# A change to a kernel

A Trainium2 kernel in raw Bass. Each change is traced through the code before it is run; then its result is given, and at the end why.

## The inputs

From the reference program:

~~~python
kernel_name = 'mk_adaln_d1_jaxref_r4_91c680'
~~~

The reference program's inputs, by name, type and shape:

~~~text
L0_attn_x: float32 [16, 512, 256]
L0_attn_Wq: float32 [512, 256]
L0_attn_Wkv_down: float32 [64, 256]
L0_attn_Wk_up: float32 [512, 64]
L0_attn_Wv_up: float32 [512, 64]
L0_attn_Wo: float32 [256, 512]
L0_ffn_Wr: float32 [256, 8]
L0_ffn_br: float32 [8]
L0_ffn_W1: float32 [8, 256, 1024]
L0_ffn_b1: float32 [8, 1024]
L0_ffn_W2: float32 [8, 1024, 256]
L0_ffn_b2: float32 [8, 256]
L0_ffn_gamma: float32 [256]
L0_ffn_beta: float32 [256]
L0_ffn_token_mask: int32 [4, 512]
L0_c: float32 [16, 256]
L0_wmod: float32 [256, 1536]
~~~

## The kernel

This version passes the check below. Parts that the changes do not touch are left out, as marked.

~~~python
from contextlib import ExitStack
import concourse.bass as bass
from concourse import mybir
F32, F32R = mybir.dt.float32, mybir.dt.float32r
U32, I32 = mybir.dt.uint32, mybir.dt.int32
ALU, ACT, AX = mybir.AluOpType, mybir.ActivationFunctionType, mybir.AxisListType
P = 128
NB, T, D = 16, 512, 256
H, R = 8, 64
KC = D // P
TC = T // P
NT = NB * T
NCH = NT // P
E, F = 8, 1024
CAP = -(-NT * 5 // (E * 4))
BLK = 256
# ... lines 17 to 19 left out
class Stream:
    def __init__(self, sem, per, step, base):
        self.sem, self.per, self.step, self.base = sem, per, step, base
    def done(self, ins):
        ins.then_inc(self.sem, self.step)
    def wait(self, eng, b, k):
        value = b * (self.per * self.step) + (k + 1) * self.step + self.base
        if not isinstance(value, int) or value > self.base:
            eng.wait_ge(self.sem, value)
def start(eng, streams):
    for stream in streams:
        if stream.base:
            eng.sem_inc(stream.sem, stream.base)
# ... lines 33 to 36 left out
        self.sem, self.parity = sem, parity
    def done(self, ins):
        ins.then_inc(self.sem, 16)
    def wait(self, eng, b):
        eng.wait_ge(self.sem, b * 8 + (16 - 8 * self.parity))
class Chain:
    def __init__(self, eng, sem):
        self.eng, self.sem, self.n = eng, sem, 0
# ... lines 45 to 48 left out
def hi_lo_matmul(eng, out, lhs, rhs, first=True, last=True):
    eng.matmul(out, lhs[0], rhs[0], start=first, stop=False)
    eng.matmul(out, lhs[0], rhs[1], start=False, stop=False)
    return eng.matmul(out, lhs[1], rhs[0], start=False, stop=last)
def rsqrt_and_shift(dve, mv, v, y, t, nmr):
    newton = [
        lambda: dve.tensor_tensor(t, y, y, ALU.mult),
        lambda: dve.scalar_tensor_tensor(out=t, in0=t, scalar=-0.5, in1=v, op0=ALU.mult, op1=ALU.mult),
        lambda: dve.scalar_tensor_tensor(out=y, in0=t, scalar=1.5, in1=y, op0=ALU.add, op1=ALU.mult)]
    return [
        lambda: dve.tensor_scalar(v, mv[:, :, 1], EPS, None, ALU.add),
        lambda: dve.tensor_scalar(t.bitcast(U32), v.bitcast(U32), 1, None, ALU.logical_shift_right),
        lambda: dve.tensor_scalar(y.bitcast(U32), t.bitcast(U32), -1.0, float(RSQRT_SEED), ALU.mult, ALU.add),
        *newton, *newton, *newton,
        lambda: dve.scalar_tensor_tensor(out=nmr, in0=mv[:, :, 0], scalar=-1.0, in1=y, op0=ALU.mult, op1=ALU.mult)]
def build_program(nc, ap, out):
    top = ExitStack()
    with top:
        def sb(name, shape, dt=F32, ctx=top):
            return ctx.enter_context(nc.sbuf_tensor(name, shape, dt))
        def sem(name, ctx=top):
            return ctx.enter_context(nc.semaphore(name))
        PS = top.enter_context(nc.psum_tensor("PS", [P, 8, 512], F32))
        h2_dram = nc.dram_tensor("h2_rows", [NT + P, D], F32).ap()
        acc_dram = nc.dram_tensor("acc_rows", [NT + P, D], F32).ap()
        mod_dram = nc.dram_tensor("mod_rows", [NB, 5, D], F32).ap()
        ktab_dram = nc.dram_tensor("key_rows", [NT + P, E], F32).ap()
        m = dict(ktab_dram=ktab_dram, PS=PS, h2_dram=h2_dram, acc_dram=acc_dram, mod_dram=mod_dram)
        m["X1"] = sb("X1", [P, NCH, D])
        m["IDENT"] = sb("IDENT", [P, P])
        m["LOGITS"] = sb("LOGITS", [P, NCH, E])
        with ExitStack() as attn:
            def sba(name, shape, dt=F32):
                return sb(name, shape, dt, attn)
            for k, shape, dt in (
                    ("AH", [P, KC, H * R], F32R), ("AL", [P, KC, H * R], F32R),
                    ("DH", [P, KC, 2 * R], F32R), ("DL", [P, KC, 2 * R], F32R),
                    ("GH", [P, H // 2, D], F32R), ("GL", [P, H // 2, D], F32R),
                    ("WR", [P, KC, E], F32), ("BR", [P, E], F32),
                    ("SA", [P, KC, NB], F32), ("CA1", [P, KC, NB], F32)):
# ... lines 89 to 98 left out
def setup(nc, ap, m, sem):
    PS, IDENT = m["PS"], m["IDENT"]
    with ExitStack() as ctx:
        def sb(name, shape, dt=F32):
            return ctx.enter_context(nc.sbuf_tensor(name, shape, dt))
        C = sb("C", [NB, D]); SG = sb("SG", [NB, D]); ST = sb("STc", [P, KC, NB])
        WM = sb("WM", [P, KC, 6 * D])
        WQ = sb("WQ", [R, H, D]); WK = sb("WK", [R, H, R]); WV = sb("WV", [R, H, R])
        WO = sb("WO", [P, KC, H * R]); WOT = sb("WOT", [R, H, D]); WD = sb("WD", [R, D])
        GB = sb("GBs", [NB, 2, D])
        MR = sb("MR", [NB, 5, D])
        MA = sb("MA", [NB, 2, D]); ZERO = sb("ZERO", [P, D])
        s_in, s_w, s_id, s_out = (sem(x) for x in ("s_in", "s_w", "s_id", "s_setout"))
# ... lines 112 to 114 left out
        silu_ps = PS[:, 0, 0:KC * NB].rearrange("p (k b) -> p k b", k=KC)
        modt_ps = PS[:, 1, 0:4 * NB].rearrange("p (j b) -> p j b", j=4)
        wdt_ps = PS[:, 2, 0:KC * R].rearrange("p (k r) -> p k r", k=KC)
        with nc.Block() as block:
            @block.sync
            def _(sp):
                sp.dma_start(C[:, :], ap["L0_c"]).then_inc(s_in, 16)
                sp.dma_start(WM[:, :, :], ap["L0_wmod"].rearrange("(k p) n -> p k n", p=P)).then_inc(s_in, 16)
                for j, name in enumerate(("L0_ffn_gamma", "L0_ffn_beta")):
                    sp.dma_start(GB[:, j, :], ap[name].partition_broadcast(NB)).then_inc(s_in, 16)
# ... lines 125 to 139 left out
            def _(pool):
                pool.memset(IDENT[:, :], 0.0).then_inc(s_id, 1)
                pool.wait_ge(s_id, 1)
                pool.affine_select(out=IDENT[:, :], in_=IDENT[:, :], compare_op=ALU.not_equal, fill=1.0, base=0,
# ... lines 144 to 146 left out
            def _(act):
                act.wait_ge(s_in, 64)
# ... lines 149 to 153 left out
                for k in range(KC):
                    act.activation(m["AH"][:, k, :], PS[:, 3 + k, :], ACT.Copy, scale=float(R) ** -0.5).then_inc(s_act, 1)
# ... lines 156 to 160 left out
                for j in range(4):
                    for odd in range(2):
                        act.activation(m["GH"][odd * R:(odd + 1) * R, j, :], PS[0:R, j, odd * D:(odd + 1) * D],
# ... lines 164 to 166 left out
            def _(pe):
                pe.wait_ge(s_id, 2)
                pe.wait_ge(s_act, SILU)
                for k in range(KC):
                    last = pe.transpose(silu_ps[:, k, :], SG[:, k * P:(k + 1) * P], IDENT[0:NB, 0:NB])
                last.then_inc(s_pe, 1)
                pe.wait_ge(s_dve, 1)
                for j in range(3):
                    for k in range(KC):
                        last = pe.matmul(PS[0:NB, 5 + j, :], ST[:, k, :], WM[:, k, j * 512:(j + 1) * 512],
                                         start=(k == 0), stop=(k == KC - 1))
                last.then_inc(s_pe, 1)
                for j in range(4):
                    for k in range(KC):
                        last = pe.matmul(modt_ps[:, j, :], WM[:, k, j * P:(j + 1) * P], ST[:, k, :],
                                         start=(k == 0), stop=(k == KC - 1))
                last.then_inc(s_pe, 1)
                pe.wait_ge(s_w, 16 * 7)
                for k in range(KC):
                    last = pe.transpose(wdt_ps[:, k, :], WD[:, k * P:(k + 1) * P], IDENT[0:R, 0:R])
                last.then_inc(s_pe, 1)
                for k in range(KC):
                    for h in range(H):
                        last = pe.matmul(PS[:, 3 + k, h * R:(h + 1) * R], WQ[:, h, k * P:(k + 1) * P], WK[:, h, :],
                                         start=True, stop=True)
                last.then_inc(s_pe, 1)
# ... lines 193 to 195 left out
                for h in range(H):
                    for k in range(KC):
                        last = pe.transpose(PS[0:R, 4 + h // 2, (h % 2) * D + k * P:(h % 2) * D + (k + 1) * P],
                                            WO[:, k, h * R:(h + 1) * R], IDENT[:, :])
                last.then_inc(s_pe, 1)
                pe.wait_ge(s_act, WOT_DONE)
                for h in range(H):
                    last = pe.matmul(PS[0:R, h // 2, (h % 2) * D:(h % 2 + 1) * D], WV[:, h, :], WOT[:, h, :],
                                     start=True, stop=True)
                last.then_inc(s_pe, 1)
            @block.vector
            def _(dve):
# ... lines 208 to 212 left out
                chain(dve.tensor_scalar(m["CA1"][:, :, :], modt_ps[:, 2:4, :], 1.0, None, ALU.add))
                for j, src in enumerate((PS[0:NB, 6, 0:D], PS[0:NB, 7, D:2 * D])):
                    sign, g = MA[:, j, :], MR[:, 4 * j, :]
                    chain(dve.tensor_scalar(sign, src, 0.0, 2.0, ALU.is_ge, ALU.mult))
                    chain(dve.tensor_scalar(sign, sign, -1.0, None, ALU.add))
                    chain(dve.tensor_tensor(g, src, sign, ALU.mult))
                    chain(dve.scalar_tensor_tensor(out=g, in0=g, scalar=0.25, in1=sign, op0=ALU.max, op1=ALU.mult))
                chain(dve.tensor_scalar(MR[:, 1, :], PS[0:NB, 7, 0:D], 1.0, None, ALU.add))
                chain(dve.tensor_copy(MR[:, 2, :], PS[0:NB, 6, D:2 * D]))
# ... lines 222 to 226 left out
                for k in range(KC):
                    chain(dve.scalar_tensor_tensor(out=m["AL"][:, k, :], in0=PS[:, 3 + k, :], scalar=float(R) ** -0.5,
                                                   in1=m["AH"][:, k, :].bitcast(F32), op0=ALU.mult,
                                                   op1=ALU.subtract))
                chain(dve.tensor_tensor(MR[:, 3, :], MR[:, 4, :], GB[:, 1, :], ALU.mult))
                dve.tensor_tensor(MR[:, 4, :], MR[:, 4, :], GB[:, 0, :], ALU.mult).then_inc(s_mr, 1)
                dve.wait_ge(s_act, GH_DONE)
                for j in range(4):
                    for odd in range(2):
                        chain(dve.tensor_tensor(m["GL"][odd * R:(odd + 1) * R, j, :], PS[0:R, j, odd * D:(odd + 1) * D],
                                                m["GH"][odd * R:(odd + 1) * R, j, :].bitcast(F32), ALU.subtract))
def attention(nc, ap, m, sem, sb):
    PS, IDENT, X1, LOGITS = m["PS"], m["IDENT"], m["X1"], m["LOGITS"]
    AH, AL, DH, DL, GH, GL, WR, BR = (m[k] for k in ("AH", "AL", "DH", "DL", "GH", "GL", "WR", "BR"))
    x_rows = ap["L0_attn_x"].rearrange("b (c p) n -> p (b c) n", p=P)
    NHI, NLO = sb("NHI", [P, KC, T], F32R), sb("NLO", [P, KC, T], F32R)
    MODB = sb("MODB", [P, 4, D])
# ... lines 244 to 250 left out
    XH, XL = sb("XH", [P, H // 2, T], F32R), sb("XL", [P, H // 2, T], F32R)
    XN1, LTF, H2 = sb("XN1", [P, TC, D]), sb("LTF", [P, T]), sb("H2", [P, TC, D])
# ... lines 253 to 255 left out
    YT, GATE = sb("YT", [P, 2, D]), sb("GATE", [P, 16])
    norm = [dict(s6=sb(f"s6_{j}", [P, TC, 6]), mv=sb(f"mv_{j}", [P, TC, 2]), v=sb(f"v_{j}", [P, TC]),
                 y=sb(f"y_{j}", [P, TC]), t=sb(f"t_{j}", [P, TC]), nmr=sb(f"nmr_{j}", [P, TC])) for j in range(2)]
    streams = []
    def S(name, per, step=1, base=1):
        streams.append(Stream(sem(name), per, step, base))
        return streams[-1]
    s_st, s_mx, s_pv = S("st", UNITS), S("mx", UNITS), S("pv", UNITS)
# ... lines 264 to 300 left out
    def exists(b):
        return not isinstance(b, int) or 0 <= b < NB
# ... lines 303 to 318 left out
    def batches(eng, body, looped=NB - 4):
        for b in (-2, -1, 0):
            body(b, b % 2)
        with eng.Fori(0, looped // 2) as i:
            for j in range(2):
                body(i * 2 + (1 + j), (1 + j) % 2)
        for b in range(1 + looped, NB + 1):
            body(b, b % 2)
    with nc.Block() as block:
        @block.sync
        def _(sp):
            def load_x(b, par, row):
                sp.dma_start(X1[:, bass.ds(row, TC), :], x_rows[:, bass.ds(row, TC), :]
                             ).then_inc(s_xin[par].sem, 16)
            def body(b, par):
# ... lines 334 to 337 left out
                elif exists(b + 3):
                    row = snap(sp, (b + 3) * TC)
                    s_norm[0].wait(sp, b + 1, 2 * TC - 1)
                    load_x(b + 3, 1 - par, row)
                for n in range(UNITS):
# ... lines 343 to 348 left out
                    if n == 31 and exists(b):
                        row = snap(sp, b + 0)
                        s_gbb.wait(sp, b - 1, TC - 1)
                        sp.dma_start(MODB[:, :, :], m["mod_dram"][bass.ds(row, 1), 0:4, :].rearrange("a j n -> (a j) n").partition_broadcast(P)
# ... lines 353 to 355 left out
        def _(pool):
# ... lines 357 to 360 left out
            start(pool, streams)
            def body(b, par):
                for n in range(UNITS):
# ... lines 364 to 370 left out
                    if exists(pb):
                        if 18 <= n < 26:
                            c = (n - 18) // 2
                            if n % 2 == 0:
                                s_xn2.wait(pool, pb, c)
                                s_hmul.done(pool.tensor_tensor(H2[:, c, :], H2[:, c, :], MODB[:, 1, :], ALU.mult))
                            else:
                                s_hmul.wait(pool, pb, c)
                                s_hadd.done(pool.tensor_tensor(H2[:, c, :], H2[:, c, :], MODB[:, 2, :], ALU.add))
                        if 26 <= n < 30:
                            c = n - 26
                            x = X1[:, bass.ds(pb * TC + c, 1), :].rearrange("p c n -> p (c n)")
                            s_gbb.done(pool.tensor_tensor(x, x, MODB[:, 3, :], ALU.add))
            batches(pool, body)
        @block.scalar
        def _(act):
            def body(b, par):
                for n in range(UNITS):
# ... lines 389 to 395 left out
                    for job in JOBS.get(n, []):
# ... lines 397 to 421 left out
                        elif kind == "n1t":
# ... lines 423 to 425 left out
                            s_nf.done(act.activation(NF[:, idx, :], bank, ACT.Identity,
                                                     bias=m["SA"][:, idx, bass.ds(jb, 1)], scale=m["CA1"][:, idx, bass.ds(jb, 1)]))
                        elif kind == "h2t":
# ... lines 429 to 432 left out
                            s_h2c.done(act.activation(H2T[:, idx, :, :], bank[:, 0:D].rearrange("p (k n) -> p k n", k=KC),
                                                      ACT.Copy))
                    if n == 30 and exists(b - 1):
                        row = snap(act, (b - 1) * T)
                        s_hadd.wait(act, b - 1, TC - 1)
                        for dram in (m["h2_dram"], m["acc_dram"]):
                            rows = dram[bass.ds(row, T), :].rearrange("(c p) n -> p c n", p=P)
                            s_h2out.done(act.dma_start(rows, H2[:, :, :]))
                    if n < 4 and exists(b + 1):
# ... lines 442 to 444 left out
                        s_xn1.done(act.activation(XN1[:, c, :], X1[:, bass.ds((b + 1) * TC + c, 1), :].rearrange("p c n -> p (c n)"),
                                                  ACT.Identity, scale=norm[0]["y"][:, c:c + 1], bias=norm[0]["nmr"][:, c:c + 1]))
                    if n in (17, 18) and exists(b - 1):
                        for c in (2 * n - 34, 2 * n - 33):
# ... lines 449 to 451 left out
                            s_xn2.done(act.activation(H2[:, c, :], X1[:, bass.ds((b - 1) * TC + c, 1), :].rearrange("p c n -> p (c n)"),
                                                      ACT.Identity, scale=norm[1]["y"][:, c:c + 1], bias=norm[1]["nmr"][:, c:c + 1]))
# ... lines 454 to 460 left out
            s_h2out.wait(act, NB - 1, 1)
        @block.vector
        def _(dve):
            def gate(which, c):
                dve.memset(GATE[:, which * 8 + c:which * 8 + c + 1], 0.0)
            def norm_stats(which, nb, chunks):
                w, st = norm[which], s_norm[which]
                if chunks[0] == 0:
                    st.wait(dve, nb, -1)
                gate(which, chunks[0])
                for c in chunks:
                    st.done(dve.bn_stats(w["s6"][:, c, :], X1[:, bass.ds(nb * TC + c, 1), :].rearrange("p c n -> p (c n)")))
                st.wait(dve, nb, 2 * chunks[0] + len(chunks) - 1)
                gate(which, 4 + chunks[0])
                for c in chunks:
                    st.done(dve.bn_aggr(w["mv"][:, c, :], w["s6"][:, c, :]))
            pending = []
            def step():
                if pending:
                    pending.pop(0)()
            def norm_scale(which, nb):
                w, st = norm[which], s_norm[which]
                def queue(k, issue):
                    def go():
                        if k == 2 * TC:
                            (s_xn1, s_xn2)[which].wait(dve, nb - 1, TC - 1)
                        st.wait(dve, nb, k - 1)
                        st.done(issue())
                    pending.append(go)
                for k, issue in enumerate(rsqrt_and_shift(dve, w["mv"][:, :, :], *(w[x][:, :] for x in ("v", "y", "t", "nmr")))):
                    queue(2 * TC + k, issue)
            def normalise(b, n, place):
# ... lines 493 to 504 left out
                elif (part, place) == (1, 1):
                    s_x.wait(dve, xb, 4 * h + 1)
                    s_x.done(dve.transpose(RECT[:, :], RDEN[:, :].unsqueeze(2).broadcast_to([R, T // 32, 32])))
                elif (part, place) == (2, 0):
# ... lines 509 to 512 left out
                    s_x.done(dve.tensor_tensor(XF[odd * R:(odd + 1) * R, p % 2, :], bank[0:R, :], RECT[:, :], ALU.mult))
            def body(b, par):
                pb, pp, nb = b - 1, 1 - par, b + 2
                for n in range(UNITS):
                    normalise(b, n, 0)
                    step()
# ... lines 519 to 526 left out
                    step()
# ... lines 528 to 532 left out
                    for job in [x for x in ORDER if (at_slot(x) + LAG[x[0]]) % UNITS == n]:
# ... lines 534 to 549 left out
                        elif kind == "proj":
# ... lines 551 to 553 left out
                            s_y.done(dve.tensor_tensor(YT[:, idx % 2, :], bank[:, 0:D], MODB[:, 0, :], ALU.mult))
                            s_y.wait(dve, jb, idx)
                            x = X1[:, bass.ds(jb * TC + idx, 1), :].rearrange("p c n -> p (c n)")
                            s_x1.done(dve.tensor_tensor(x, YT[:, idx % 2, :], x, ALU.add))
# ... lines 558 to 573 left out
                        elif kind == "lg":
                            s_lg.wait(dve, jb, idx)
                            s_lgc.done(dve.tensor_tensor(
                                LOGITS[:, bass.ds(jb * TC, TC), :], bank[:, 0:TC * E].rearrange("p (c e) -> p c e", c=TC),
                                BR[:, :].unsqueeze(1).broadcast_to([P, TC, E]), ALU.add))
                    step()
# ... lines 580 to 587 left out
                    step()
            batches(dve, body)
        @block.tensor
        def _(pe):
            pe.wait_ge(s_const, 5)
            def body(b, par):
                for n in range(UNITS):
# ... lines 595 to 612 left out
                    for job in JOBS.get(n, []):
# ... lines 614 to 623 left out
                        elif kind == "q":
                            s_nhl.wait(pe, jb, 3)
                            cols = slice(2 * idx * R, 2 * (idx + 1) * R)
                            for k in range(KC):
                                last = hi_lo_matmul(pe, bank, (AH[:, k, cols], AL[:, k, cols]),
                                                    (NHI[:, k, :], NLO[:, k, :]), k == 0, k == KC - 1)
                            s_q.done(last)
                        elif kind == "lat":
                            s_nhl.wait(pe, jb, 3)
                            for k in range(KC):
                                last = hi_lo_matmul(pe, bank, (DH[:, k, :], DL[:, k, :]),
                                                    (NHI[:, k, :], NLO[:, k, :]), k == 0, k == KC - 1)
                            s_lat.done(last)
                        elif kind == "vt":
                            s_latc.wait(pe, jb, 2)
                            for c in range(TC):
                                last = pe.transpose(bank[:, c * P:(c + 1) * P], LTF[:, c * P:(c + 1) * P], IDENT[:, :])
                            s_vt.done(last)
                        elif kind == "n1t":
                            s_xn1.wait(pe, jb, TC - 1)
                            for c in range(TC):
                                last = pe.transpose(bank[:, c * P:(c + 1) * P], XN1[:, c, idx * P:(idx + 1) * P], IDENT[:, :])
                            s_n1t.done(last)
                        elif kind == "proj":
# ... lines 648 to 650 left out
                            for p in range(H // 2):
                                last = hi_lo_matmul(pe, bank[:, 0:D], (XH[:, p, rows], XL[:, p, rows]),
                                                    (GH[:, p, :], GL[:, p, :]), p == 0, p == H // 2 - 1)
                            s_proj.done(last)
                        elif kind == "h2t":
                            s_hadd.wait(pe, jb, idx)
                            for k in range(KC):
                                last = pe.transpose(bank[:, k * P:(k + 1) * P], H2[:, idx, k * P:(k + 1) * P], IDENT[:, :])
                            s_h2t.done(last)
                        elif kind == "lg":
                            s_h2c.wait(pe, jb, TC - 1)
                            for c in range(TC):
                                for k in range(KC):
                                    last = pe.matmul(bank[:, c * E:(c + 1) * E], H2T[:, c, k, :], WR[:, k, :],
                                                     start=(k == 0), stop=(k == KC - 1))
                            s_lg.done(last)
# ... lines 667 to 673 left out
                        bank = pv_bank(h)
                        pe.matmul(bank, V1[:, vp, c, :], PH[:, u % 4, :], start=(c == 0), stop=False)
                        pe.matmul(bank, V2[:, vp, c, :], PH[:, u % 4, :], start=False, stop=False)
                        s_plo.wait(pe, tb, u)
                        s_pv.done(pe.matmul(bank, V1[:, vp, c, :], PL[:, u % 4, :], start=False, stop=(c == TC - 1)))
            batches(pe, body)
def route(nc, ap, m, sem, sb):
    PS, IDENT, LOGITS = m["PS"], m["IDENT"], m["LOGITS"]
    NS = NCH // TC
# ... lines 683 to 688 stand in the diff
    RANK8 = sb("RANK8", [P, E])
    KT, JUNK, GT, EQT, SEL, SCAN, DST, ZT = (sb(x, [P, T]) for x in ("KT", "JUNK", "GT", "EQT", "SEL", "SCAN", "DST", "ZT"))
    DIFF, DIFM = sb("DIFF", [P, P], I32), sb("DIFM", [P, P], I32)
    SAME, LOWER, ONES = sb("SAME", [P, P]), sb("LOWER", [P, P]), sb("ONES", [P, P])
    BITU, BITF = sb("BITU", [P, 31], U32), sb("BITF", [P, 31])
    CAND, OFF = sb("CAND", [P, 1], U32), sb("OFF", [P, 1], U32)
    CNT = sb("CNT", [P, 8])
    ECOLI, ECOL = sb("ECOLI", [P, 1], I32), sb("ECOL", [P, 1])
    D1, D12 = sb("D1", [P, NCH]), sb("D12", [P, 2, NCH])
# ... lines 698 to 704 stand in the diff
    s_pool, s_dve, s_exp, s_key, s_tab = (sem(x) for x in ("s_rpool", "s_rdve", "s_rexp", "s_rkey", "s_rtab"))
    s_kt, s_sum, s_cnt, s_tot, s_dt = (sem(x) for x in ("s_rkt", "s_rsum", "s_rcnt", "s_rtot", "s_rdt"))
    s_ob, s_oa, s_mm, s_list, s_nb, s_dd = (sem(x) for x in ("s_rob", "s_roa", "s_rmm", "s_rlist", "s_rnb", "s_rdd"))
    s_db, s_ab, s_oe = sem("s_rdb"), sem("s_rab"), sem("s_roe")
    STEP = 5
    NBITS = 30
    POOL_CONSTS, MASKS_DONE = 7 + 2 * NBITS + 4, 3
    kt_ps = PS[:, 0, :]
    cnt_ps, off_ps, tot_ps = PS[:, 1, 0:1], PS[:, 2, 0:1], PS[:, 3, 0:1]
    dt_ps = PS[:, 4, :]
    list_ps, nb_ps = PS[:, 5, 0:SLOTC], PS[:, 6, 0:E]
    def by_expert(x):
        return x.unsqueeze(2).broadcast_to([P, NCH, E])
    with nc.Block() as block:
        @block.gpsimd
        def _(pool):
# ... lines 721 to 725 left out
            link(pool.iota(RANK8[:, :], pattern=[[-1, E]], base=E, channel_multiplier=0, allow_small_or_imprecise_dtypes=True))
            link(pool.iota(DIFF[:, :], pattern=[[1, P]], base=P, channel_multiplier=-1))
            link(pool.iota(ECOLI[:, :], pattern=[[0, 1]], base=0, channel_multiplier=1))
            link(pool.iota(IOT[:, :], pattern=[[1, P]], base=0, channel_multiplier=0, allow_small_or_imprecise_dtypes=True))
            link(pool.iota(SPARE[:, :], pattern=[[0, 1]], base=NT + 1, channel_multiplier=1, allow_small_or_imprecise_dtypes=True))
            for j in range(2):
                link(pool.iota(TOK1[:, j, :].rearrange("p (a b) -> p a b", a=TC), pattern=[[P, TC], [TC * P, NS]], base=1,
                               channel_multiplier=1, allow_small_or_imprecise_dtypes=True))
            for k in range(NBITS):
                pool.memset(BITU[:, k:k + 1], 1 << (NBITS - 1 - k)).then_inc(s_pool, 1)
                pool.memset(BITF[:, k:k + 1], float(1 << (NBITS - 1 - k))).then_inc(s_pool, 1)
            pool.memset(BITU[:, NBITS:], 0).then_inc(s_pool, 1)
# ... lines 738 to 748 stand in the diff
            act.activation(EX[:, :], DEN[:, :], ACT.Exp).then_inc(s_exp, 1)
            act.wait_ge(s_kt, 1)
            act.activation(KT[:, :], kt_ps, ACT.Copy).then_inc(s_exp, 1)
        @block.sync
        def _(sp):
            sp.wait_ge(s_key, TC)
            rows = ktab[0:NT, :].rearrange("(c q p) e -> q p c e", p=P, q=TC)
            for q in range(TC):
                sp.dma_start(rows[q], KEY[:, q, :, :]).then_inc(s_tab, 16)
            sp.wait_ge(s_pool, POOL_CONSTS)
            sp.dma_start(ktab[NT:NT + P, :], ZP[:, 0:E]).then_inc(s_tab, 16)
            sp.wait_ge(s_tab, 16 * (TC + 1))
        @block.tensor
        def _(pe):
            pe.wait_ge(s_key, TC)
            for q in range(TC):
                last = pe.transpose(kt_ps[:, q * P:(q + 1) * P], KEY[:, q, :, :].rearrange("p c e -> p (c e)"), IDENT[:, :])
            last.then_inc(s_kt, 1)
            pe.wait_ge(s_dve, MASKS_DONE)
            with pe.Fori(0, NBITS) as i:
                pe.wait_ge(s_cnt, i + 1)
                pe.matmul(cnt_ps, SAME[:, :], CNT[:, 0:1], start=True, stop=True).then_inc(s_sum, 1)
            pe.wait_ge(s_tot, 1)
            pe.matmul(tot_ps, SAME[:, :], CNT[:, 1:2], start=True, stop=True)
            pe.matmul(off_ps, LOWER[:, :], CNT[:, 2:3], start=True, stop=True).then_inc(s_sum, 1)
            pe.wait_ge(s_tot, 2)
            pe.matmul(tot_ps, SAME[:, :], CNT[:, 3:4], start=True, stop=True)
            pe.matmul(off_ps, LOWER[:, :], CNT[:, 3:4], start=True, stop=True).then_inc(s_sum, 1)
            pe.wait_ge(s_tot, 3)
            for q in range(TC):
                last = pe.transpose(dt_ps[:, q * P:(q + 1) * P], DST[:, q * P:(q + 1) * P], IDENT[:, :])
# ... lines 780 to 792 stand in the diff
            n = [0]
            def link(ins):
                ins.then_inc(s_dve, 1)
                n[0] += 1
                dve.wait_ge(s_dve, n[0])
            dve.wait_ge(s_pool, 7)
            link(dve.tensor_scalar(DIFM[:, :], DIFF[:, :], E - 1, None, ALU.bitwise_and))
            link(dve.tensor_scalar(SAME[:, :], DIFM[:, :], 0.0, None, ALU.is_equal))
            link(dve.scalar_tensor_tensor(out=LOWER[:, :], in0=DIFF[:, :], scalar=float(P), in1=SAME[:, :],
                                          op0=ALU.is_gt, op1=ALU.mult))
            rank8 = RANK8[:, :].unsqueeze(1).broadcast_to([P, NCH, E])
            link(dve.tensor_reduce(M1[:, :], LOGITS[:, :, :], AX.X, ALU.max))
            link(dve.tensor_tensor(EQ[:, :, :], LOGITS[:, :, :], by_expert(M1[:, :]), ALU.is_equal))
            link(dve.tensor_tensor(EQ[:, :, :], EQ[:, :, :], rank8, ALU.mult))
            link(dve.tensor_reduce(I1[:, :], EQ[:, :, :], AX.X, ALU.max))
            link(dve.tensor_tensor(OH1[:, :, :], rank8, by_expert(I1[:, :]), ALU.is_equal))
            link(dve.scalar_tensor_tensor(out=L2[:, :, :], in0=OH1[:, :, :], scalar=-3.0e38, in1=LOGITS[:, :, :],
                                          op0=ALU.mult, op1=ALU.add))
# ... lines 811 to 813 left out
            link(dve.tensor_tensor(EQ[:, :, :], L2[:, :, :], by_expert(M2[:, :]), ALU.is_equal))
            link(dve.tensor_tensor(EQ[:, :, :], EQ[:, :, :], rank8, ALU.mult))
            link(dve.tensor_reduce(I2[:, :], EQ[:, :, :], AX.X, ALU.max))
            link(dve.tensor_tensor(OH2[:, :, :], rank8, by_expert(I2[:, :]), ALU.is_equal))
            dve.wait_ge(s_exp, 1)
            link(dve.tensor_scalar(DEN[:, :], EX[:, :], 1.0, None, ALU.add))
            link(dve.reciprocal(W1[:, :], DEN[:, :]))
            link(dve.tensor_tensor(W2[:, :], EX[:, :], W1[:, :], ALU.mult))
            link(dve.tensor_tensor(EQ[:, :, :], OH1[:, :, :], OH2[:, :, :], ALU.add))
            link(dve.tensor_tensor(OH1[:, :, :], OH1[:, :, :], by_expert(W1[:, :]), ALU.mult))
            link(dve.tensor_tensor(OH2[:, :, :], OH2[:, :, :], by_expert(W2[:, :]), ALU.mult))
            link(dve.tensor_tensor(OH1[:, :, :], OH1[:, :, :], OH2[:, :, :], ALU.add))
            for q in range(TC):
                dve.scalar_tensor_tensor(out=KEY[:, q, :, :], in0=EQ[:, q::TC, :], scalar=-1.0, in1=OH1[:, q::TC, :],
                                         op0=ALU.add, op1=ALU.add).then_inc(s_key, 1)
# ... lines 829 to 831 left out
            with dve.Fori(0, NBITS // STEP) as i:
                for r in range(STEP):
                    bit = i * STEP + r
                    dve.wait_ge(s_db, bit + 1)
                    dve.tensor_scalar(JUNK[:, :], KT[:, :], CAND[:, :].bitcast(F32), None, ALU.is_ge, ALU.add,
                                      accum_out=CNT[:, 0:1]).then_inc(s_cnt, 1)
                    dve.wait_ge(s_sum, bit + 1)
                    dve.tensor_scalar(OFF[:, :], cnt_ps, float(CAP), BITF[:, bass.ds(bit, 1)], ALU.is_lt, ALU.mult).then_inc(s_ab, 1)
                    dve.wait_ge(s_ab, bit + 1)
                    dve.scalar_tensor_tensor(out=CAND[:, :], in0=CAND[:, :], scalar=OFF[:, :], in1=BITU[:, bass.ds(bit + 1, 1)],
# ... lines 842 to 844 left out
            link(dve.tensor_scalar(GT[:, :], KT[:, :], thr, None, ALU.is_gt, ALU.add, accum_out=CNT[:, 1:2]))
            link(dve.tensor_scalar(EQT[:, :], KT[:, :], thr, None, ALU.is_equal, ALU.add, accum_out=CNT[:, 2:3]))
            dve.sem_inc(s_tot, 1)
            link(dve.tensor_tensor_scan(SCAN[:, :], EQT[:, :], ZT[:, :], 0.0, ALU.add, ALU.add))
            link(dve.tensor_scalar(ECOLI[:, :], ECOLI[:, :], E - 1, None, ALU.bitwise_and))
            link(dve.tensor_scalar(ECOL[:, :], ECOLI[:, :], float(CAP), float(-1 - BIG), ALU.mult, ALU.add))
            dve.wait_ge(s_sum, NBITS + 1)
            link(dve.tensor_scalar(CNT[:, 4:5], tot_ps, -1.0, float(CAP), ALU.mult, ALU.add))
            link(dve.tensor_tensor(CNT[:, 4:5], CNT[:, 4:5], off_ps, ALU.subtract))
            link(dve.scalar_tensor_tensor(out=SEL[:, :], in0=SCAN[:, :], scalar=CNT[:, 4:5], in1=EQT[:, :],
                                          op0=ALU.is_le, op1=ALU.mult))
            link(dve.tensor_tensor(SEL[:, :], SEL[:, :], GT[:, :], ALU.add))
            link(dve.tensor_reduce(CNT[:, 3:4], SEL[:, :], AX.X, ALU.add))
            dve.sem_inc(s_tot, 1)
            link(dve.tensor_tensor_scan(SCAN[:, :], SEL[:, :], ZT[:, :], 0.0, ALU.add, ALU.add))
            dve.wait_ge(s_sum, NBITS + 2)
            link(dve.tensor_tensor(CNT[:, 5:6], ECOL[:, :], off_ps, ALU.add))
            link(dve.scalar_tensor_tensor(out=DST[:, :], in0=SCAN[:, :], scalar=CNT[:, 5:6], in1=SEL[:, :],
                                          op0=ALU.add, op1=ALU.mult))
            link(dve.tensor_scalar(CNT[:, 6:7], tot_ps, 0.0, None, ALU.is_gt))
            for j in range(1, -(-CAP // BLK)):
                link(dve.scalar_tensor_tensor(out=CNT[:, 6:7], in0=tot_ps, scalar=float(j * BLK), in1=CNT[:, 6:7],
                                              op0=ALU.is_gt, op1=ALU.add))
            link(dve.tensor_scalar(NBD[:, :], IDENT[:, 0:E], CNT[:, 6:7], None, ALU.mult))
# ... lines 869 to 874 left out
            link(dve.tensor_tensor_scan(cum, nb, z, 0.0, ALU.add, ALU.add))
            link(dve.tensor_tensor_scan(cua, act_, z, 0.0, ALU.add, ALU.add))
            link(dve.tensor_tensor(cum, cum, nb, ALU.subtract))
            link(dve.tensor_tensor(cua, cua, act_, ALU.subtract))
            for j, row in enumerate((nb, cum, cua)):
                link(dve.tensor_copy(m["INFO"][:, j * E:(j + 1) * E], row))
            dve.wait_ge(s_dt, 1)
            by_tok = dt_ps.rearrange("p (n e) -> p n e", e=E)
            link(dve.tensor_reduce(D12[:, 0, :], by_tok, AX.X, ALU.min))
            link(dve.tensor_tensor(EQ[:, :, :], by_tok, by_expert(D12[:, 0, :]), ALU.is_equal))
            link(dve.scalar_tensor_tensor(out=EQ[:, :, :], in0=EQ[:, :, :], scalar=float(BIG), in1=by_tok,
                                          op0=ALU.mult, op1=ALU.add))
            link(dve.tensor_reduce(D12[:, 1, :], EQ[:, :, :], AX.X, ALU.min))
            link(dve.tensor_scalar(DI[:, :], D12[:, :, :].rearrange("p j n -> p (j n)"), float(BIG), None, ALU.add))
            link(dve.tensor_scalar(AI[:, :], DI[:, :], 7, None, ALU.logical_shift_right))
            link(dve.tensor_scalar(BI[:, :], DI[:, :], P - 1, None, ALU.bitwise_and))
# ... lines 891 to 904 stand in the diff
def experts(nc, ap, m, sem, sb):
    PS, IDENT, IDX, INFO = m["PS"], m["IDENT"], m["IDX"], m["INFO"]
    FC, BT = F // P, BLK // P
    MAXB = CAP // BLK
    GATES_USED = 4 + BT
    assert CAP % BLK == 0
    W1F, W2F = sb("W1F", [P, KC, F]), sb("W2F", [P, FC, D])
    W1H, W1L = sb("W1H", [P, KC, F], F32R), sb("W1L", [P, KC, F], F32R)
    W2H, W2L = sb("W2H", [P, FC, D], F32R), sb("W2L", [P, FC, D], F32R)
    B1R, B1, B2 = sb("B1R", [E * FC, P]), sb("B1", [P, E * FC]), sb("B2", [P, E, D])
    XG, GK, TOKG, TOKS = sb("XG", [P, BT, D]), sb("GK", [P, BT, E]), sb("TOKG", [P, BT], U32), sb("TOKS", [P, BT], U32)
    XTH, XTL = sb("XTH", [P, KC, BLK], F32R), sb("XTL", [P, KC, BLK], F32R)
    HF, HH, HL = sb("HF", [P, 4, BLK]), sb("HH", [P, 4, BLK], F32R), sb("HL", [P, 4, BLK], F32R)
    YS, GATES, GATE = sb("YS", [P, BT, D]), sb("GATES", [P, BT]), sb("GATEp", [P, GATES_USED + 1])
    streams = []
    def S(name, per, step=1, base=1):
        streams.append(Stream(sem(name), per, step, base))
        return streams[-1]
# ... lines 923 to 933 left out
    def y_bank(t):
        return PS[:, 5 + t, 0:D]
    def each(eng, expert, block):
        with eng.Fori(0, E) as e:
            nb = eng.value_load(INFO[0:1, bass.ds(e, 1)], min_val=0, max_val=MAXB)
            g0 = eng.value_load(INFO[0:1, bass.ds(e + E, 1)], min_val=0, max_val=E * MAXB)
            a = eng.value_load(INFO[0:1, bass.ds(e + 2 * E, 1)], min_val=0, max_val=E)
            with eng.If(nb > 0):
                if expert is not None:
                    expert(e, a, g0)
                if block is not None:
                    with eng.Fori(0, nb) as k:
                        block(e, a, g0 + k, k)
    with nc.Block() as blk:
        @blk.sync
        def _(sp):
# ... lines 950 to 953 left out
            def expert(e, a, g):
                k_row, f_row = sp.snap(e * KC), sp.snap(e * FC)
                s_w1l.wait(sp, a, -1)
                s_w1.done(sp.dma_start(W1F[:, :, :], w1[:, bass.ds(k_row, KC), :]))
                s_w2l.wait(sp, a, -1)
                s_w2.done(sp.dma_start(W2F[:, :, :], w2[:, bass.ds(f_row, FC), :]))
            each(sp, expert, None)
        @blk.gpsimd
        def _(pool):
            start(pool, streams)
            pool.iota(TOKS[:, :].bitcast(I32), pattern=[[0, BT]], base=NT, channel_multiplier=1).then_inc(s_init, 1)
# ... lines 965 to 967 left out
            def gate(j):
                pool.tensor_tensor(GATE[:, j:j + 1], GATE[:, GATES_USED:], GATE[:, GATES_USED:], ALU.add)
            def scatter(g):
                s_y.wait(pool, g, -1)
                for t in range(BT):
# ... lines 973 to 975 left out
                    off = bass.IndirectOffsetOnAxis(ap=TOKS[:, t:t + 1], axis=0)
                    s_sc.done(pool.indirect_dma_start(out=m["acc_dram"], out_offset=off, in_=YS[:, t, :], in_offset=None,
                                                      compute_op=ALU.add))
            def block(e, a, g, k):
                s_toks.wait(pool, g, -1)
                gate(0)
                for t in range(BT):
                    s_tokg.done(pool.tensor_copy(TOKG[:, t:t + 1], IDX[:, bass.ds(e * (CAP // P) + k * BT + t, 1)]))
# ... lines 984 to 986 left out
                for t in range(BT):
                    off = bass.IndirectOffsetOnAxis(ap=TOKG[:, t:t + 1], axis=0)
# ... lines 989 to 991 left out
                for t in range(BT):
                    off = bass.IndirectOffsetOnAxis(ap=TOKG[:, t:t + 1], axis=0)
# ... lines 994 to 1005 left out
        def _(act):
# ... lines 1007 to 1012 left out
            def block(e, a, g, k):
                for f in range(FC):
                    s_m1.wait(act, g, f)
                    s_hl.wait(act, g, max(f - 4, -1))
                    s_gelu.done(act.activation(HF[:, f % 4, :], h_bank(f), ACT.Gelu, bias=B1[:, bass.ds(e * FC + f, 1)]))
# ... lines 1018 to 1022 left out
        def _(dve):
# ... lines 1024 to 1028 left out
            def block(e, a, g, k):
# ... lines 1030 to 1038 left out
                for t in range(BT):
                    s_gate.done(dve.tensor_copy(GATES[:, t:t + 1], GK[:, t, bass.ds(e, 1)]))
# ... lines 1041 to 1048 left out
                for t in range(BT):
                    s_y.done(dve.tensor_tensor(YS[:, t, :], y_bank(t), B2[:, bass.ds(e, 1), :].rearrange("p a n -> p (a n)"), ALU.add))
                s_y.wait(dve, g, BT - 1)
                s_gate.wait(dve, g, BT - 1)
                for t in range(BT):
                    s_y.done(dve.tensor_scalar(YS[:, t, :], YS[:, t, :], GATES[:, t:t + 1], None, ALU.mult))
# ... lines 1055 to 1057 left out
        def _(pe):
            def block(e, a, g, k):
                s_gx.wait(pe, g, 0)
                s_xl.wait(pe, g, -1)
                for c in range(KC):
                    for t in range(BT):
                        last = pe.transpose(xt_bank[:, c * BLK + t * P:c * BLK + (t + 1) * P], XG[:, t, c * P:(c + 1) * P], IDENT[:, :])
                s_t.done(last)
                s_w1l.wait(pe, a, 0)
                def mm1(f):
                    s_gelu.wait(pe, g, max(f - 4, -1))
                    cols = slice(f * P, (f + 1) * P)
                    for c in range(KC):
                        if f == 0:
                            s_xl.wait(pe, g, c)
                        last = hi_lo_matmul(pe, h_bank(f), (W1H[:, c, cols], W1L[:, c, cols]),
                                            (XTH[:, c, :], XTL[:, c, :]), c == 0, c == KC - 1)
                    s_m1.done(last)
                def mm2(f):
# ... lines 1077 to 1080 left out
                    for t in range(BT):
                        rows = slice(t * P, (t + 1) * P)
                        last = hi_lo_matmul(pe, y_bank(t), (HH[:, f % 4, rows], HL[:, f % 4, rows]),
                                            (W2H[:, f, :], W2L[:, f, :]), f == 0, f == FC - 1)
                    s_m2.done(last)
                for f in range(FC + 2):
                    if f < FC:
                        mm1(f)
                    if f >= 2:
                        mm2(f - 2)
            pe.wait_ge(s_b, 32)
            pe.transpose(xt_bank[:, 0:E * FC], B1R[:, :], IDENT[0:E * FC, 0:E * FC]).then_inc(s_b1t, 1)
            pe.wait_ge(s_b1, 1)
            each(pe, None, block)
def last_norm(nc, out, m, sem, sb):
# ... lines 1096 to 1125 stand in the diff
                st, k = s_n[par], 0
                s_xn[par].wait(dve, i, -1)
                for q in range(GB):
# ... lines 1129 to 1135 stand in the diff
                for c in range(GC):
                    st.done(dve.bn_aggr(MV[:, par, c, :], S6[:, par, c, :]))
                k += GC + 1
                for issue in rsqrt_and_shift(dve, MV[:, par, :, :], VAR[:, par, :], Y[:, par, :], TMP[:, par, :], NMR[:, par, :]):
                    st.wait(dve, i, k - 1)
                    st.done(issue())
                    k += 1
                assert k == OPS
# ... lines 1144 to 1152 stand in the diff
                stats(i, 1)
                scale(i, 0)
                stats(i + 1, 0)
                scale(i, 1)
            stats(GROUPS // 2 - 1, 1)
            scale(GROUPS // 2 - 1, 0)
# ... lines 1159 to 1181 stand in the diff
def kernel(**inputs):
    import numpy as np
    import concourse.bacc as bacc
    from concourse.bass_utils import run_bass_kernel_spmd as run
    nc = bacc.Bacc("TRN2", target_bir_lowering=False, num_devices=1)
    arrays, aps = {}, {}
    for name, value in inputs.items():
        arrays[f"in_{name}"] = np.ascontiguousarray(value)
        aps[name] = nc.dram_tensor(f"in_{name}", arrays[f"in_{name}"].shape, mybir.dt.from_np(arrays[f"in_{name}"].dtype),
                                   kind="ExternalInput").ap()
    out = nc.dram_tensor("out_x", (NB, T, D), F32, kind="ExternalOutput").ap()
    build_program(nc, aps, out)
    return run(nc, [arrays], core_ids=[0]).results[0]["out_x"]
~~~

## The check

Each version is built for the chip and then run in the instruction-level simulator with its race detector on. The run must end, and the outputs must be finite and agree with the reference within bounds. A version can fail by a data race, a semaphore race, a deadlock, NaN or inf, wrong values, a read of memory that it has not written, or a refusal by the build. The simulator fills memory that was never written with NaN and refuses most reads of bytes that still belong to an earlier tile.

## Change 1, to the kernel above

~~~diff
--- before.py
+++ after.py
@@ -683,6 +683,7 @@
     BIG = 127 * P
     SLOTC = E * CAP // P
     RING = 8
+    STEPS = 2 * NCH // RING
     EQ, OH1, OH2, L2 = (sb(x, [P, NCH, E]) for x in ("EQ", "OH1", "OH2", "L2"))
     KEY = sb("KEY", [P, TC, NS, E])
     M1, M2, I1, I2, EX, W1, W2, DEN = (sb(x, [P, NCH]) for x in ("M1", "M2", "I1", "I2", "EX", "W1", "W2", "DENr"))
@@ -698,7 +699,8 @@
     DI, AI, BI = (sb(x, [P, 2 * NCH], U32) for x in ("DI", "AI", "BI"))
     AF, BF = sb("AF", [P, 2 * NCH]), sb("BF", [P, 2 * NCH])
     TOK1, IOT = sb("TOK1", [P, 2, NCH]), sb("IOT", [P, P])
-    OB, OE, OA, ZP = sb("OB", [P, RING, P]), sb("OE", [P, RING, SLOTC]), sb("OA", [P, RING, SLOTC]), sb("ZP", [P, P])
+    OB, OE, OA = sb("OB", [P, 2, RING, P]), sb("OE", [P, 2, RING, SLOTC]), sb("OA", [P, 2, RING, SLOTC])
+    ZP = sb("ZP", [P, P])
     SPARE, LF = sb("SPARE", [P, 1]), sb("LF", [P, SLOTC])
     NBR, NBD = sb("NBR", [1, 6, E]), sb("NBD", [P, E])
     ktab = m["ktab_dram"]
@@ -738,11 +740,14 @@
             pool.memset(ZT[:, :], 0.0).then_inc(s_pool, 1)
             pool.memset(ZP[:, :], 0.0).then_inc(s_pool, 1)
             pool.memset(ONES[:, :], 1.0).then_inc(s_pool, 1)
-            with pool.Fori(0, 2 * NCH // RING) as i:
-                pool.wait_ge(s_oe, i + 1)
-                pool.tensor_tensor(OA[:, :, :], OE[:, :, :],
-                                   TOK1[:, :, :].rearrange("p j n -> p (j n)")[:, bass.ds(i * RING, RING)].unsqueeze(2).broadcast_to([P, RING, SLOTC]),
-                                   ALU.mult).then_inc(s_oa, 1)
+            tok = TOK1[:, :, :].rearrange("p j n -> p (j n)")
+            with pool.Fori(0, STEPS // 2) as i:
+                for par in range(2):
+                    j = i * 2 + par
+                    pool.wait_ge(s_oe, j + 1)
+                    pool.tensor_tensor(OA[:, par, :, :], OE[:, par, :, :],
+                                       tok[:, bass.ds(j * RING, RING)].unsqueeze(2).broadcast_to([P, RING, SLOTC]),
+                                       ALU.mult).then_inc(s_oa, 1)
         @block.scalar
         def _(act):
             act.wait_ge(s_dd, 1)
@@ -780,13 +785,15 @@
             last.then_inc(s_dt, 1)
             pe.matmul(nb_ps, ONES[:, :], NBD[:, :], start=True, stop=True).then_inc(s_nb, 1)
             pe.wait_ge(s_pool, POOL_CONSTS)
-            for r in range(RING):
-                pe.matmul(list_ps, ZP[:, :], ZP[:, 0:SLOTC], start=(r == 0), stop=False).then_inc(s_mm, 1)
-            with pe.Fori(0, 2 * NCH // RING) as i:
-                pe.wait_ge(s_ob, i + 1)
-                pe.wait_ge(s_oa, i + 1)
-                for r in range(RING):
-                    pe.matmul(list_ps, OB[:, r, :], OA[:, r, :], start=False, stop=False).then_inc(s_mm, 1)
+            for par in range(2):
+                pe.matmul(list_ps, ZP[:, :], ZP[:, 0:SLOTC], start=(par == 0), stop=False).then_inc(s_mm, 1)
+            with pe.Fori(0, STEPS // 2) as i:
+                for par in range(2):
+                    pe.wait_ge(s_ob, i * 2 + (par + 1))
+                    pe.wait_ge(s_oa, i * 2 + (par + 1))
+                    for r in range(RING):
+                        last = pe.matmul(list_ps, OB[:, par, r, :], OA[:, par, r, :], start=False, stop=False)
+                    last.then_inc(s_mm, 1)
             pe.matmul(list_ps, ZP[:, :], ZP[:, 0:SLOTC], start=False, stop=True).then_inc(s_list, 1)
         @block.vector
         def _(dve):
@@ -891,14 +898,16 @@
             link(dve.tensor_copy(BF[:, :], BI[:, :]))
             link(dve.tensor_copy(AF[:, :], AI[:, :]))
             dve.sem_inc(s_dd, 1)
-            with dve.Fori(0, 2 * NCH // RING) as i:
-                dve.wait_ge(s_mm, (i + 1) * RING)
-                dve.tensor_tensor(OE[:, :, :], IOT[:, 0:SLOTC].unsqueeze(1).broadcast_to([P, RING, SLOTC]),
-                                  AF[:, bass.ds(i * RING, RING)].unsqueeze(2).broadcast_to([P, RING, SLOTC]),
-                                  ALU.is_equal).then_inc(s_oe, 1)
-                dve.tensor_tensor(OB[:, :, :], IOT[:, :].unsqueeze(1).broadcast_to([P, RING, P]),
-                                  BF[:, bass.ds(i * RING, RING)].unsqueeze(2).broadcast_to([P, RING, P]),
-                                  ALU.is_equal).then_inc(s_ob, 1)
+            with dve.Fori(0, STEPS // 2) as i:
+                for par in range(2):
+                    j = i * 2 + par
+                    dve.wait_ge(s_mm, j + 1)
+                    dve.tensor_tensor(OE[:, par, :, :], IOT[:, 0:SLOTC].unsqueeze(1).broadcast_to([P, RING, SLOTC]),
+                                      AF[:, bass.ds(j * RING, RING)].unsqueeze(2).broadcast_to([P, RING, SLOTC]),
+                                      ALU.is_equal).then_inc(s_oe, 1)
+                    dve.tensor_tensor(OB[:, par, :, :], IOT[:, :].unsqueeze(1).broadcast_to([P, RING, P]),
+                                      BF[:, bass.ds(j * RING, RING)].unsqueeze(2).broadcast_to([P, RING, P]),
+                                      ALU.is_equal).then_inc(s_ob, 1)
             dve.wait_ge(s_list, 1)
             link(dve.tensor_scalar(LF[:, :], list_ps, 0.0, SPARE[:, :], ALU.is_equal, ALU.mult))
             link(dve.scalar_tensor_tensor(out=m["IDX"][:, :], in0=list_ps, scalar=-1.0, in1=LF[:, :], op0=ALU.add, op1=ALU.add))
@@ -1096,30 +1105,31 @@
     X1 = m["X1"]
     GB = 4
     GC, GROUPS = GB * TC, NB // GB
-    A, GBG = sb("A", [P, 2, GC, D]), sb("GBG", [P, NB, D])
+    A, GBG = sb("A", [P, NCH, D]), sb("GBG", [P, NB, D])
     S6, MV = sb("S6", [P, 2, GC, 6]), sb("MV", [P, 2, GC, 2])
     VAR, Y, TMP, NMR = (sb(x, [P, 2, GC]) for x in ("VAR", "Yr", "TMP", "NMR"))
     GATE = sb("GATEt", [P, 2 * (GB + 1)])
     OPS = 2 * GC + 1 + GB + RSQRT_OPS
-    streams = []
     def S(name, per, step=1, base=1):
-        streams.append(Stream(sem(name), per, step, base))
-        return streams[-1]
+        return Stream(sem(name), per, step, base)
     s_in = [[S(f"tin{par}{q}", 1, 16) for q in range(GB)] for par in range(2)]
     s_n, s_xn, s_mul, s_add = ([S(f"{x}{par}", per) for par in range(2)] for x, per in (
         ("tn", OPS), ("txn", GC), ("tmul", GB), ("tadd", GB)))
     s_gbg, s_out = sem("tgbg"), sem("tout")
     acc_rows = m["acc_dram"][0:NT, :].rearrange("(c p) n -> p c n", p=P)
     out_rows = out.rearrange("b (c p) n -> p (b c) n", p=P)
+    def chunk(i, par, c):
+        return A[:, bass.ds((i * 2 + par) * GC + c, 1), :].rearrange("p c n -> p (c n)")
     with nc.Block() as block:
         @block.sync
         def _(sp):
+            start(sp, s_in[0] + s_in[1])
             with sp.Fori(0, GROUPS // 2) as i:
                 for par in range(2):
                     for q in range(GB):
                         row = sp.snap((i * 2 + par) * GC + q * TC)
-                        s_add[par].wait(sp, i, -1)
-                        s_in[par][q].done(sp.dma_start(A[:, par, q * TC:(q + 1) * TC, :], acc_rows[:, bass.ds(row, TC), :]))
+                        s_n[par].wait(sp, i, -1)
+                        s_in[par][q].done(sp.dma_start(A[:, bass.ds(row, TC), :], acc_rows[:, bass.ds(row, TC), :]))
         @block.vector
         def _(dve):
             def stats(i, par):
@@ -1129,7 +1139,7 @@
                     s_in[par][q].wait(dve, i, 0)
                     st.done(dve.memset(GATE[:, par * GB + q:par * GB + q + 1], 0.0))
                     for c in range(q * TC, (q + 1) * TC):
-                        st.done(dve.bn_stats(S6[:, par, c, :], A[:, par, c, :]))
+                        st.done(dve.bn_stats(S6[:, par, c, :], chunk(i, par, c)))
                     k += TC + 1
                 st.wait(dve, i, k - 1)
                 st.done(dve.memset(GATE[:, 2 * GB + par:2 * GB + par + 1], 0.0))
@@ -1144,9 +1154,10 @@
             def scale(i, par):
                 for q in range(GB):
                     s_xn[par].wait(dve, i, (q + 1) * TC - 1)
-                    a = A[:, par, q * TC:(q + 1) * TC, :]
+                    a = A[:, bass.ds((i * 2 + par) * GC + q * TC, TC), :]
                     g = GBG[:, bass.ds((i * 2 + par) * GB + q, 1), :].broadcast_to([P, TC, D])
                     s_mul[par].done(dve.tensor_tensor(a, a, g, ALU.mult))
+            start(dve, s_n + s_mul)
             stats(0, 0)
             dve.wait_ge(s_gbg, 16)
             with dve.Fori(0, GROUPS // 2 - 1) as i:
@@ -1159,23 +1170,25 @@
             scale(GROUPS // 2 - 1, 1)
         @block.scalar
         def _(act):
+            start(act, s_xn)
+            s_in[0][GB - 1].wait(act, 0, 0)
             act.dma_start(GBG[:, :, :], m["mod_dram"][:, 4, :].partition_broadcast(P)).then_inc(s_gbg, 16)
             with act.Fori(0, GROUPS // 2) as i:
                 for par in range(2):
                     s_n[par].wait(act, i, OPS - 1)
                     for c in range(GC):
-                        s_xn[par].done(act.activation(A[:, par, c, :], A[:, par, c, :], ACT.Identity, scale=Y[:, par, c:c + 1],
+                        s_xn[par].done(act.activation(chunk(i, par, c), chunk(i, par, c), ACT.Identity, scale=Y[:, par, c:c + 1],
                                                       bias=NMR[:, par, c:c + 1]))
         @block.gpsimd
         def _(pool):
-            start(pool, streams)
+            start(pool, s_add)
             with pool.Fori(0, GROUPS // 2) as i:
                 for par in range(2):
                     for q in range(GB):
                         row = pool.snap((i * 2 + par) * GC + q * TC)
                         s_mul[par].wait(pool, i, q)
                         x = X1[:, bass.ds(row, TC), :]
-                        s_add[par].done(pool.tensor_tensor(x, x, A[:, par, q * TC:(q + 1) * TC, :], ALU.add))
+                        s_add[par].done(pool.tensor_tensor(x, x, A[:, bass.ds(row, TC), :], ALU.add))
                         s_add[par].wait(pool, i, q)
                         pool.dma_start(out_rows[:, bass.ds(row, TC), :], x).then_inc(s_out, 16)
             pool.wait_ge(s_out, 16 * NB)
~~~

### Trace

1. The hunks in order.
- Route sizes: `STEPS = 2 * NCH // RING` is new. OB, OE and OA gain a leading dimension of 2, and ZP gets its own line.
- Pool loop: `STEPS // 2` trips times two parities; it touches OA, OE, TOK1, s_oe, s_oa.
- PE loop: 2 zero matmuls instead of 8, and one s_mm increment per step instead of per matmul; bank 5.
- DVE loop: waits `s_mm >= j + 1`, writes OE and OB at slot par, increments s_oe and s_ob.
- last_norm sizes: A becomes `[P, NCH, D]`; the streams list goes; `chunk` is new.
- Sync: starts s_in, waits on s_n instead of s_add, and loads into A at row.
- DVE: reads and scales A by row; starts s_n and s_mul.
- Act: starts s_xn, waits on s_in[0][3] before the GBG load, uses `chunk`.
- Pool: starts s_add only, reads A by row.

2. Numbers for route. NT = 8192, NCH = 64, CAP = ceil(40960/32) = 1280, SLOTC = 8·1280/128 = 80, RING = 8, STEPS = 16. There are 8 trips of two, so j runs 0..15 and `bass.ds(j * RING, RING)` ends at 128, the width of AF, BF and tok. OB is 8 KiB, OE and OA 5 KiB each: growth of 9 KiB. The three loops agree on 16 steps.

3. Does the s_mm credit match two slots? The zero matmuls bring s_mm to 2.
- DVE j=0 waits 1 and j=1 waits 2; both are met after the zero matmuls.
- j=2 waits 3, which is the increment on the last matmul of PE step 0. The tensor-engine page of the Trainium skill says matmuls complete in program order, so all 8 reads of slot 0 are over.
- j=9 waits 10 = 2 + 8, the end of step 7, the last user of slot 1.
- j=15 waits 16 = 2 + 14, the end of step 13. The final value is 18.

PE needs s_ob and s_oa at `i * 2 + (par + 1)`: 1, 2, ..., 16, each from the DVE or Pool step of that index. No cycle forms, because step j of DVE needs only PE step j−2.

4. Can Pool still be reading OE slot 0 when DVE rewrites it at j=2? PE step 0 passed `wait_ge(s_oa, 1)`, whose increment rides on Pool's tensor_tensor of step 0. s_mm = 3 therefore implies that read is done.

Can Pool overwrite OA slot 0 while PE reads it? Pool j=2 waits s_oe ≥ 3, and that DVE instruction came after `s_mm >= 3`. The chain orders it. OE is split over Q7 cores, but the semaphore wait covers every core.

5. Does PSUM start out right? The first zero matmul has `start=(par == 0)`, which clears the bits of bank 5 over all four quadrants and writes 80 zero columns. The second adds zero. All later ones accumulate with start=False, and nb_ps is in bank 6. ZP is ready through `wait_ge(s_pool, POOL_CONSTS)`: 7 links, 60 bit memsets and 4 more make 71. DVE reads list_ps only after s_list, carried by the closing matmul. No two engines share bank 5 at once.

6. DVE neighbours inside a step: the OE write and then the OB write, disjoint outputs, with inputs IOT, AF and BF complete through link. No read-after-write without a wait. All start at partition 0, so the quadrant hazard has no A instruction. OE, OB and OA are all in SBUF, legal for GpSimd and VectorE.

7. last_norm space. A is 64·256·4 = 64 KiB, GBG 16 KiB, X1 64 KiB, LOGITS 2 KiB, plus small tiles: about 150 KiB. The lines that close the phase contexts are left out. But route (about 45 KiB), experts (about 76 KiB), old last_norm (about 50 KiB) and the 67 KiB of persistent tiles would exceed 208 KiB together in the passing code, so at least one phase releases its tiles. The same `sb` argument is passed to each phase in name only: `route`, `experts` and `last_norm` each take an `sb`.

8. Does every stream with base 1 still get started? s_in by sync, s_n and s_mul by DVE, s_xn by Act, s_add by Pool: five of five, each by its own producer before its first `done`. Every argument is a flat list (`s_in[0] + s_in[1]`, `s_n + s_mul`).

9. First waits. Sync at i=0 waits `s_n[par] >= 1`; `start(dve, s_n + s_mul)` precedes all DVE work. DVE stats(0,0) skips its s_xn wait, since the integer value 1 is not above base, then waits for s_in at 17. If loop stats(0,1) waits `s_xn[1] >= 1`, Act's start gives it before Act's own wait on s_in[0][3]. Act's new wait needs 17 = 1 + 16, which sync's fourth load supplies without Act. GBG then lands, and DVE passes `s_gbg >= 16` after stats(0,0), which does not need GBG. No cycle.

10. Second trip. Sync at i=1 par 0 waits `s_n[0] >= OPS + 1`, the end of stats(0,0); par 1 needs stats(0,1). DVE does stats(0,1), scale(0,0), stats(1,0), so the loads for (1,0) are available before stats(1,0). After the loop, stats(1,1) waits s_in[1][q] ≥ 33, and sync was released by stats(0,1). Act handles (0,0), (0,1), (1,0), (1,1) in the same order; scale(1,0) waits `s_xn[0]` up to 33.

Could the second load's increments fill the first load's count? The second is issued only after stats(0,par), in which DVE saw 17 on each s_in[par][q], so the first had fully landed. Act's wait for 17 can be late, but only the first load can bring the value to 17.

11. Is dropping the s_add wait safe for A? Rows are `(i*2+par)*16 + q*4`: (0,0) 0..15, (0,1) 16..31, (1,0) 32..47, (1,1) 48..63. No row is loaded twice, so no slot is reused. Each row goes from load, to bn_stats (after s_in), to Act in place (after s_n at OPS−1, which follows all bn_stats), to DVE mult (after s_xn), to the Pool add (after s_mul q). `chunk` and the `bass.ds` slices give the same rows in all four. GBG index `(i*2+par)*4+q` ends at 15.

12. Small tiles still reused per parity: S6, MV, Y, NMR. stats(1,0) waits `s_xn[0] >= 17`, meaning Act finished 16 activations that read Y and NMR, and Act had waited for all of stats(0,0). That guard is unchanged and holds.

13. Earlier, sync's first load sat behind Pool's start. Now it depends only on DVE's. Could the load of acc_dram, or A's bytes, meet unfinished experts' scatters? The tail of Pool's experts program is left out. The passing code lets Act write GBG, and route's Pool write iotas into fresh tiles, with no wait at block entry, so the end of a Block must order engines. Completion of the scatters must be ensured by the end of experts' Block, since Pool's start alone never waited for DMA data.

14. Registers: Act now forms dynamic addresses for 32 chunks per trip; attention forms similar ones on X1. The Trainium skill does not say where the limit on such values is, which leaves a small doubt.

15. Weighing: the riskiest access is sync's load into A without the s_add wait, closed by `A[:, bass.ds(row, TC), :]` over 64 distinct rows. The route ring is closed by `dve.wait_ge(s_mm, j + 1)` with two initial credits. No fault was found; the forecast is that the version passes, with the residual risk in phase-boundary ordering and dynamic addressing.

Verdict before the run: it passes the check (chance of passing: 87 in 100).

### Result

The version passed the check.

## Why change 1 passed

A near version failed with a semaphore race:

~~~text
SemaphoreRace: DVE (I-11607) waits for semaphore $206 txn0 >= 5, which can be met by Pool (I-12099) (incremented it to 1), Activation (I-11802) (incremented it to 2), Activation (I-11811) (incremented it to 3), Activation (I-11820) (incremented it to 4), Activation (I-11829) (incremented it to 5) and also by Activation (I-11802) (incremented it to 2), Activation (I-11811) (incremented it to 3), Activation (I-11820) (incremented it to 4), Activation (I-11829) (incremented it to 5), Activation (I-11838) (incremented it to 6), Activation (I-11847) (incremented it to 7), Activation (I-11856) (incremented it to 8), Activation (I-11865) (incremented it to 9), Activation (I-11874) (incremented it t [cut]
~~~

From that version to this one:

~~~diff
--- before.py
+++ after.py
@@ -1111,8 +1111,6 @@
     GATE = sb("GATEt", [P, 2 * (GB + 1)])
     OPS = 2 * GC + 1 + GB + RSQRT_OPS
-    streams = []
     def S(name, per, step=1, base=1):
-        streams.append(Stream(sem(name), per, step, base))
-        return streams[-1]
+        return Stream(sem(name), per, step, base)
     s_in = [[S(f"tin{par}{q}", 1, 16) for q in range(GB)] for par in range(2)]
     s_n, s_xn, s_mul, s_add = ([S(f"{x}{par}", per) for par in range(2)] for x, per in (
@@ -1126,4 +1124,5 @@
         @block.sync
         def _(sp):
+            start(sp, s_in[0] + s_in[1])
             with sp.Fori(0, GROUPS // 2) as i:
                 for par in range(2):
@@ -1159,4 +1158,5 @@
                     g = GBG[:, bass.ds((i * 2 + par) * GB + q, 1), :].broadcast_to([P, TC, D])
                     s_mul[par].done(dve.tensor_tensor(a, a, g, ALU.mult))
+            start(dve, s_n + s_mul)
             stats(0, 0)
             dve.wait_ge(s_gbg, 16)
@@ -1171,4 +1171,5 @@
         @block.scalar
         def _(act):
+            start(act, s_xn)
             s_in[0][GB - 1].wait(act, 0, 0)
             act.dma_start(GBG[:, :, :], m["mod_dram"][:, 4, :].partition_broadcast(P)).then_inc(s_gbg, 16)
@@ -1181,5 +1182,5 @@
         @block.gpsimd
         def _(pool):
-            start(pool, streams)
+            start(pool, s_add)
             with pool.Fori(0, GROUPS // 2) as i:
                 for par in range(2):
~~~

The fragile place is the starting value of each stream. The kernel before change 1 had Pool run `start(pool, streams)`, in creation order: the s_in streams, tn, txn, tmul and last tadd. Sync's first load waited on `s_add[par]`, so every load, and all work fed by it, followed Pool's starts of the earlier streams.

Change 1 moves that wait to `s_n[par].wait(sp, i, -1)`. In the near version Pool still started everything, and tn0 comes before txn0. Sync could load, DVE compute statistics and Activation increment txn0 with nothing ordering Pool's own increment of txn0 before that. The message shows this: DVE's wait for txn0 >= 5 can be met by Pool's I-12099 plus four Activation increments, or, as far as the cut message prints, by Activation increments alone.

The passing version has `start(act, s_xn)` at the head of Activation's program, ahead of its own `done` calls. `start(dve, s_n + s_mul)`, `start(sp, s_in[0] + s_in[1])` and `start(pool, s_add)` do the same for the others. Each start now precedes its producer's increments in one instruction stream, so txn0 reaches 5 only as 1 + 4.

The rule that a wait may not be met by different sets of unordered increments comes from the message. By this reasoning, in this near version a late Pool increment could only delay the wait, not let it pass before the four Activation results it stands for.

On a chip. No chip run of this version is shown, and a pass in the simulator leaves that open.

The trace in hindsight. Step 8 decided the real risk: "each by its own producer before its first `done`". It stated that ordering correctly, but never said why the change needed it: the moved sync wait removed the old order behind Pool's last start; step 13 noticed that order but applied it to the scatters alone. Step 15 named A's load as the riskiest access instead.

Recounted and right: 16 steps, final s_mm 18, POOL_CONSTS 71, s_in at 17 and 33, s_xn[0] at 17 and 33, 64 distinct rows.

Step 7's "The same `sb` argument is passed to each phase" and step 13's claim on Block ends rest on left-out lines or inference. The pass settles, for build and simulator, the doubts on space, phase order and dynamic addresses.

To carry over. When a wait moves to another semaphore, check which base increments the old wait also ordered. Where a base of 1 is added by an engine other than the stream's producer, and nothing orders the waiting engine after that base, each producer increment that a wait does not count must be ordered after that base or after that wait.
